# Second pass of the ViT block: residual added in place in h, stores taken from h, and the last pairs' residual moved to the vector engine with their own semaphore

A Trainium2 kernel in raw Bass, reviewed for correctness before it was run.

## The reference

~~~python
import numpy as np
import jax
import jax.numpy as jnp
def _softmax(x, axis=-1):
    return jax.nn.softmax(x, axis=axis)
def _gelu(x):
    return jax.nn.gelu(x, approximate=True)
def _silu(x):
    return jax.nn.silu(x)
def _sigmoid(x):
    return jax.nn.sigmoid(x)
def _layernorm(x, axis=-1, eps=1e-05):
    m = jnp.mean(x, axis=axis, keepdims=True)
    v = jnp.var(x, axis=axis, keepdims=True)
    return (x - m) / jnp.sqrt(v + eps)
def _scatter_add(tgt, idx, src, axis=0):
    return tgt.at[idx].add(src)
def _segment_sum(src, seg, n):
    return jax.ops.segment_sum(src, seg, n)
kernel_name = 'mk_vit_tower_cls_d1_tok_img1024_r4_0a2d14'
def setup_inputs(seed: int=0):
    np.random.seed(seed)
    _w = jnp.asarray
    def _rec_inputs():
        import jax
        import jax.numpy as jnp
        _rk = jax.random.key(seed)
        x = -0.00016672 + 0.999947 * jax.random.normal(jax.random.fold_in(_rk, 1), (64, 3, 96, 96), jnp.float32)
        cls_tok = 0.02 * jax.random.normal(jax.random.fold_in(_rk, 5), (1, 1, 256), jnp.float32)
        return (x, cls_tok)
    x, cls_tok = _rec_inputs()
    def _L0_tok_setup():
        import jax, jax.numpy as jnp
        import numpy as np
        P = 16
        DIM = 256
        CH = 3
        H = W_IMG = 96
        BATCH = 64
        PATCH_DIM = CH * P * P
        def positional_embedding(dim):
            d = dim // 2
            w = jnp.power(10000.0 * jnp.ones(d, dtype=jnp.float32), 2.0 * jnp.arange(d, dtype=jnp.float32) / d)
            sin = jnp.sin(w)
            cos = jnp.cos(w)
            return jnp.stack([sin, cos], axis=1).reshape(-1)
        key = jax.random.key(seed)
        k1, k2, k3 = jax.random.split(key, 3)
        x = jax.random.normal(k1, (BATCH, CH, H, W_IMG), dtype=jnp.float32)
        W = jax.random.normal(k2, (DIM, PATCH_DIM), dtype=jnp.float32) * (1.0 / np.sqrt(PATCH_DIM))
        b = jax.random.normal(k3, (DIM,), dtype=jnp.float32) * 0.02
        return {'x': x, 'W': W, 'b': b}
    _L0_tok_all = _L0_tok_setup()
    _L0_tok_in = {k: v for k, v in _L0_tok_all.items() if k in ('W', 'b')}
    del _L0_tok_all
    def _L0_attn_setup():
        import jax, jax.numpy as jnp
        import numpy as np
        B, T, C = (4, 512, 256)
        NUM_HEADS = 16
        OUT_DIM = 256
        HEAD_DIM = OUT_DIM // NUM_HEADS
        key = jax.random.key(seed)
        kx, kk, kq, kv, kp = jax.random.split(key, 5)
        return {'x': jax.random.normal(kx, (B, T, C), dtype=jnp.float32), 'W_key': jax.random.normal(kk, (OUT_DIM, C), dtype=jnp.float32), 'W_query': jax.random.normal(kq, (OUT_DIM, C), dtype=jnp.float32), 'W_value': jax.random.normal(kv, (OUT_DIM, C), dtype=jnp.float32), 'W_proj': jax.random.normal(kp, (OUT_DIM, OUT_DIM), dtype=jnp.float32)}
    _L0_attn_all = _L0_attn_setup()
    _L0_attn_in = {k: v for k, v in _L0_attn_all.items() if k in ('W_key', 'W_query', 'W_value', 'W_proj')}
    del _L0_attn_all
    def _L0_ffn_setup():
        import jax, jax.numpy as jnp
        import numpy as np
        FP8_MAX = 448.0
        def quant_fp8(x):
            amax = jnp.max(jnp.abs(x)).astype(jnp.float32)
            scale = jnp.minimum(FP8_MAX / jnp.maximum(amax, 1e-12), FP8_MAX)
            x_fp8 = jnp.clip(x * scale, -FP8_MAX, FP8_MAX).astype(jnp.float8_e4m3fn)
            return (x_fp8, 1.0 / scale)
        key = jax.random.key(seed)
        k1, k2, k3 = jax.random.split(key, 3)
        B, S, IN, OUT = (4, 2048, 256, 256)
        input = jax.random.normal(k1, (B, S, IN), dtype=jnp.float32)
        bound = 1.0 / np.sqrt(IN)
        weight = jax.random.uniform(k2, (OUT, IN), dtype=jnp.float32, minval=-bound, maxval=bound)
        bias = jax.random.uniform(k3, (OUT,), dtype=jnp.float32, minval=-bound, maxval=bound)
        return {'input': input, 'weight': weight, 'bias': bias}
    _L0_ffn_all = _L0_ffn_setup()
    _L0_ffn_in = {k: v for k, v in _L0_ffn_all.items() if k in ('weight', 'bias')}
    del _L0_ffn_all
    return {'x': x, 'cls_tok': cls_tok, 'L0_tok_W': _L0_tok_in['W'], 'L0_tok_b': _L0_tok_in['b'], 'L0_attn_W_key': _L0_attn_in['W_key'], 'L0_attn_W_query': _L0_attn_in['W_query'], 'L0_attn_W_value': _L0_attn_in['W_value'], 'L0_attn_W_proj': _L0_attn_in['W_proj'], 'L0_ffn_weight': _L0_ffn_in['weight'], 'L0_ffn_bias': _L0_ffn_in['bias']}
def reference(x, cls_tok, L0_tok_W, L0_tok_b, L0_attn_W_key, L0_attn_W_query, L0_attn_W_value, L0_attn_W_proj, L0_ffn_weight, L0_ffn_bias):
    import jax
    import jax.numpy as jnp
    def _L0_tok_ref(x, W, b):
        import jax, jax.numpy as jnp
        import numpy as np
        P = 16
        DIM = 256
        CH = 3
        H = W_IMG = 96
        BATCH = 64
        PATCH_DIM = CH * P * P
        def positional_embedding(dim):
            d = dim // 2
            w = jnp.power(10000.0 * jnp.ones(d, dtype=jnp.float32), 2.0 * jnp.arange(d, dtype=jnp.float32) / d)
            sin = jnp.sin(w)
            cos = jnp.cos(w)
            return jnp.stack([sin, cos], axis=1).reshape(-1)
        n, c, h_full, w_full = x.shape
        h, w = (h_full // P, w_full // P)
        patches = x.reshape(n, c, h, P, w, P)
        patches = patches.transpose(0, 2, 4, 3, 5, 1)
        patches = patches.reshape(n, h * w, P * P * c)
        y = jnp.einsum('npd,ed->npe', patches, W) + b
        pos = positional_embedding(DIM)
        return y + pos
    def _L0_attn_ref(x, W_key, W_query, W_value, W_proj):
        import jax, jax.numpy as jnp
        import numpy as np
        B, T, C = (4, 512, 256)
        NUM_HEADS = 16
        OUT_DIM = 256
        HEAD_DIM = OUT_DIM // NUM_HEADS
        b, t, c = x.shape
        h, hd = (NUM_HEADS, HEAD_DIM)
        inv_sqrt_c = c ** (-0.5)
        def proj(W):
            return jnp.einsum('btc,oc->bto', x, W).reshape(b, t, h, hd).transpose(0, 2, 1, 3) * inv_sqrt_c
        k = proj(W_key)
        q = proj(W_query)
        v = proj(W_value)
        scores = jnp.einsum('bhqd,bhkd->bhqk', q, k) * hd ** (-0.5)
        causal = jnp.tril(jnp.ones((t, t), dtype=bool))
        scores = jnp.where(causal, scores, -jnp.inf)
        weight = jax.nn.softmax(scores, axis=-1)
        out = jnp.einsum('bhqk,bhkd->bhqd', weight, v)
        out = out.transpose(0, 2, 1, 3).reshape(b, t, h * hd)
        out = jnp.einsum('bto,po->btp', out, W_proj) * W_proj.shape[-1] ** (-0.5)
        return out
    def _L0_ffn_ref(input, weight, bias):
        import jax, jax.numpy as jnp
        import numpy as np
        FP8_MAX = 448.0
        def quant_fp8(x):
            amax = jnp.max(jnp.abs(x)).astype(jnp.float32)
            scale = jnp.minimum(FP8_MAX / jnp.maximum(amax, 1e-12), FP8_MAX)
            x_fp8 = jnp.clip(x * scale, -FP8_MAX, FP8_MAX).astype(jnp.float8_e4m3fn)
            return (x_fp8, 1.0 / scale)
        prev_shape = input.shape
        x2d = input.reshape(-1, weight.shape[1])
        w_fp8, w_scale = quant_fp8(weight)
        x_fp8, x_scale = quant_fp8(x2d)
        acc = jnp.matmul(x_fp8.astype(jnp.float32), w_fp8.astype(jnp.float32).T)
        out2d = (acc * (x_scale * w_scale) + bias).astype(jnp.bfloat16)
        out = out2d.reshape(*prev_shape[:-1], weight.shape[0]).astype(input.dtype)
        return out
    h = _L0_tok_ref(x, L0_tok_W, L0_tok_b)
    h = jnp.concatenate([jnp.broadcast_to(cls_tok, (h.shape[0], 1, h.shape[2])), h], axis=1)
    h = h + _L0_attn_ref(_layernorm(h, axis=-1), L0_attn_W_key, L0_attn_W_query, L0_attn_W_value, L0_attn_W_proj)
    h = h + _L0_ffn_ref(_layernorm(h, axis=-1), L0_ffn_weight, L0_ffn_bias)
    return h
_drawn_inputs = setup_inputs
def setup_inputs(seed=0):
    import zlib
    import numpy as np
    out = dict(_drawn_inputs(seed))
    spreads = {}
    factors = {'L0_tok_b': 2.744}
    for name, (base, spread) in spreads.items():
        noise = np.random.default_rng([zlib.crc32(name.encode()), seed]).standard_normal(out[name].shape)
        drawn = base * np.exp(spread * noise) if base else spread * noise
        out[name] = jnp.asarray(drawn.astype(out[name].dtype))
    for name, factor in factors.items():
        out[name] = (out[name] * factor).astype(out[name].dtype)
    return out
~~~

## The kernel before

This version passed the check below.

Parts that the change does not touch are left out, as marked.

~~~python
from contextlib import ExitStack
import concourse.bass as bass
from concourse import mybir
ACT = mybir.ActivationFunctionType
ALU = mybir.AluOpType
F32 = mybir.dt.float32
F32R = mybir.dt.float32r
BF16 = mybir.dt.bfloat16
F16 = mybir.dt.float16
I32 = mybir.dt.int32
AX_X = mybir.AxisListType.X
IMAGES, CHANNELS, SIDE, PATCH = 64, 3, 96, 16
DIM, HEADS = 256, 16
HEAD = DIM // HEADS
TOKENS = 1 + (SIDE // PATCH) ** 2
PER_GROUP = 3
ROWS = PER_GROUP * TOKENS
GROUPS = -(-IMAGES // PER_GROUP)
LAST_ROWS = (IMAGES - (GROUPS - 1) * PER_GROUP) * TOKENS
PATCH_DIM = CHANNELS * PATCH * PATCH
CHUNKS = PATCH_DIM // 128
HALVES = DIM // 128
EPS = 1e-5
FP8_MAX = 448.0
SCORE_SCALE = (DIM ** -0.5) ** 2 * HEAD ** -0.5
ONES = 1.0 / (DIM ** -0.5) ** 2
MASKED = -(2.0 ** 100)
MASK_ROW = 64
PAIRS = GROUPS // 2
AUX = MASK_ROW + TOKENS + PER_GROUP
VW = HEAD + 1
PARTS = 3
WARM_UP = 11
KEEP = 6
def vit_block(nc, x, w_tok, row_add, row_pos, w_q, w_k, w_v, w_proj, w_ffn, ffn_bias,
              ident, parity, aux_slots, mask_keys, aux_queries, out):
    with ExitStack() as ctx:
        def sb(name, shape, dt=F32):
            return ctx.enter_context(nc.sbuf_tensor(name, shape, dt))
        def sem(name):
            return ctx.enter_context(nc.semaphore(name))
# ... lines 42 to 61 left out
        warm = sb("warm", [128, 4 * ROWS], BF16)
        h = sb("h", [ROWS, GROUPS, DIM])
        normed = sb("normed", [ROWS, GROUPS, DIM])
        group_amax = sb("group_amax", [ROWS, GROUPS])
        x_sb = [sb(f"x_sb{p}", [128, CHUNKS, ROWS]) for p in range(2)]
        x_high = [sb(f"x_high{p}", [128, CHUNKS, ROWS], F32R) for p in range(2)]
# ... lines 68 to 86 left out
        probs_high = sb("probs_high", [ROWS, HEADS, ROWS], F16)
        probs_low = sb("probs_low", [ROWS, HEADS, ROWS], F16)
        weighted = sb("weighted", [ROWS, HEADS, VW])
        inv_sum = sb("inv_sum", [ROWS, HEADS])
        attn = sb("attn", [ROWS, HEADS, HEAD])
        attn_high = sb("attn_high", [128, HALVES, ROWS], F32R)
        attn_low = sb("attn_low", [128, HALVES, ROWS], F32R)
        amax_col = sb("amax_col", [128, 2])
        amax_all = sb("amax_all", [128, 2])
        amax_inv = sb("amax_inv", [128, 2])
        fp8_scale = sb("fp8_scale", [128, 2])
        fp8_unscale = sb("fp8_unscale", [128, 2])
        unscale = sb("unscale", [128, 1])
        w_t = sb("w_t", [128, HALVES * DIM])
        w_magic = sb("w_magic", [128, HALVES * DIM])
        w_sum = sb("w_sum", [128, HALVES * DIM])
        w_fp8 = sb("w_fp8", [128, HALVES, DIM], BF16)
        y_scaled = [sb(f"y_scaled{p}", [ROWS, 2 * DIM]) for p in range(2)]
        y_magic = [sb(f"y_magic{p}", [ROWS, 2 * DIM]) for p in range(2)]
        y_sum = [sb(f"y_sum{p}", [ROWS, 2 * DIM]) for p in range(2)]
        y_fp8 = [sb(f"y_fp8{p}", [ROWS, 2, DIM], BF16) for p in range(2)]
        y_fp8_t = [sb(f"y_fp8_t{p}", [128, 4, 112], BF16) for p in range(2)]
        ffn = [sb(f"ffn{p}", [ROWS, 2, DIM], BF16) for p in range(2)]
        result = [sb(f"result{p}", [ROWS, 2, DIM]) for p in range(2)]
        bank = [ctx.enter_context(nc.psum_tensor(f"bank{b}", [128, 512], F32)) for b in range(4)]
        scores = [ctx.enter_context(nc.psum_tensor(f"scores{b}", [128, 2, 512], F32)) for b in range(2)]
        x_loaded = [sem(f"x_loaded{p}") for p in range(2)]
        w_tok_loaded = [sem(f"w_tok_loaded{part}") for part in range(2)]
        row_terms_loaded = sem("row_terms_loaded")
        masks_loaded = sem("masks_loaded")
        consts_loaded = sem("consts_loaded")
        qk_weights_loaded, v_weights_loaded = sem("qk_weights_loaded"), sem("v_weights_loaded")
        ln_high_ready = sem("ln_high_ready")
        qk_weights_high, qk_weights_ready = sem("qk_weights_high"), sem("qk_weights_ready")
        late_weights_loaded = sem("late_weights_loaded")
        w_ffn_loaded = sem("w_ffn_loaded")
        row_add_ready = sem("row_add_ready")
        w_high_ready, w_low_ready = sem("w_high_ready"), sem("w_low_ready")
        x_high_ready, x_low_ready = sem("x_high_ready"), sem("x_low_ready")
        q_high_ready, q_low_ready, v_high_ready, v_rest_ready, v_middle_ready, v_parts_ready, probs_low_ready, pv_summed = [
            sem(n) for n in ("q_high_ready", "q_low_ready", "v_high_ready", "v_rest_ready", "v_middle_ready", "v_parts_ready", "probs_low_ready", "pv_summed")]
        ln_low_ready, attn_low_ready, v_weights_high, v_weights_ready, proj_weights_high, proj_weights_ready, warm_ready = [
            sem(n) for n in ("ln_low_ready", "attn_low_ready", "v_weights_high", "v_weights_ready", "proj_weights_high", "proj_weights_ready", "warm_ready")]
        h_kept, h2_kept = sem("h_kept"), sem("h2_kept")
        pool_consts = sem("pool_consts")
        zeroed = sem("zeroed")
        k_high_ready = sem("k_high_ready")
        masks_ready = sem("masks_ready")
        ident_ready = sem("ident_ready")
        tok_done, h_added, stats_done, aggr_done, eps_added, rstd_ready, ln_ready = [
            sem(n) for n in ("tok_done", "h_added", "stats_done", "aggr_done", "eps_added", "rstd_ready", "ln_ready")]
        t1_done, q_done, k_done, v_done, q_copied, k_copied, v_copied = [
            sem(n) for n in ("t1_done", "q_done", "k_done", "v_done", "q_copied", "k_copied", "v_copied")]
        scores_done, max_ready, mt_done, shift_high, shift_ready, shifted_done, exp_done = [
            sem(n) for n in ("scores_done", "max_ready", "mt_done", "shift_high", "shift_ready", "shifted_done", "exp_done")]
        pv_done, sum_inverted, attn_ready, t2_done, t2_copied, proj_done, h2_added = [
            sem(n) for n in ("pv_done", "sum_inverted", "attn_ready", "t2_done", "t2_copied", "proj_done", "h2_added")]
        stats2_done, aggr2_done, eps2_added, rstd2_ready, normed_ready, amax_ready = [
            sem(n) for n in ("stats2_done", "aggr2_done", "eps2_added", "rstd2_ready", "normed_ready", "amax_ready")]
        col_ready, amax_spread, amax_reduced = [sem(n) for n in ("col_ready", "amax_spread", "amax_reduced")]
        scale_step, w_step, w_ready, x_scale_ready = [
            sem(n) for n in ("scale_step", "w_step", "w_ready", "x_scale_ready")]
        y_scaled_done, y_exponent, y_magic_done, y_summed, y_rounded = [
            sem(n) for n in ("y_scaled_done", "y_exponent", "y_magic_done", "y_summed", "y_rounded")]
        y_turned, y_t_copied, ffn_done, ffn_ready, result_ready = [
            sem(n) for n in ("y_turned", "y_t_copied", "ffn_done", "ffn_ready", "result_ready")]
        stored = [sem(f"stored{p}") for p in range(2)]
        def groups(n):
            return min(n, GROUPS) if isinstance(n, int) else n
        def wait(eng, semaphore, n):
            if not isinstance(n, int) or n > 0:
                eng.wait_ge(semaphore, n)
        def rows_of(g):
            return LAST_ROWS if isinstance(g, int) and g == GROUPS - 1 else ROWS
        def runs(i, lead):
            return not isinstance(i, int) or 0 <= i + lead < GROUPS
        def pass_one(eng, step, after={}):
            for i in range(-4, 2):
                step(i, i % 4)
                if i in after:
                    after[i]()
            with eng.Fori(2, GROUPS - 7, 4) as i:
                for k in range(4):
                    step(i + k if k else i, (2 + k) % 4)
            for i in range(GROUPS - 4, GROUPS + 2):
                step(i, i % 4)
        def pass_two(eng, step):
            for u in range(5):
                step(u, u % 2)
            with eng.Fori(5, PAIRS - 3, 2) as u:
                step(u, 1)
                step(u + 1, 0)
            for u in range(PAIRS - 2, PAIRS):
                step(u, u % 2)
        SLOT_HEAD = [(half * 8 + (2 * b + j) * 2 + e) for b in range(2) for j in range(2) for half in range(2) for e in range(2)]
        out_rows = out.rearrange("b t d -> (b t) d")
        block = ctx.enter_context(nc.Block())
        @block.sync
        def _(sp):
            sp.dma_start(x_sb[0][:, :, :], x[0]).then_inc(x_loaded[0], 16)
            for part in range(2):
                cs = slice(part * CHUNKS // 2, (part + 1) * CHUNKS // 2)
                sp.dma_start(w_tok_sb[:, cs, :], w_tok[:, cs, :]).then_inc(w_tok_loaded[part], 16)
            sp.dma_start(x_sb[1][:, :, :], x[1]).then_inc(x_loaded[1], 16)
            sp.dma_start(row_add_sb[:, :], row_add).then_inc(row_terms_loaded, 16)
            sp.dma_start(row_pos_sb[:, :], row_pos).then_inc(row_terms_loaded, 16)
            sp.dma_start(ident_sb[:, :], ident).then_inc(consts_loaded, 16)
            sp.dma_start(parity_sb[:, :], parity).then_inc(consts_loaded, 16)
            sp.dma_start(w_q_sb[:, :, :], w_q).then_inc(qk_weights_loaded, 16)
            sp.dma_start(w_k_sb[:, :, :], w_k).then_inc(qk_weights_loaded, 16)
            sp.dma_start(w_v_sb[:, :, :], w_v).then_inc(v_weights_loaded, 16)
            sp.dma_start(aux_queries_sb[:, :], aux_queries).then_inc(masks_loaded, 16)
            sp.dma_start(aux_slots_sb[:, :], aux_slots).then_inc(masks_loaded, 16)
            sp.dma_start(mask_keys_sb[:, :], mask_keys).then_inc(masks_loaded, 16)
            def load_patches(g, p):
                sp.wait_ge(x_low_ready, g - 1)
                sp.dma_start(x_sb[p][:, :, :], x[g]).then_inc(x_loaded[p], 16)
            load_patches(2, 0)
            sp.dma_start(w_ffn_sb[:, :, :], w_ffn).then_inc(w_ffn_loaded, 16)
            sp.dma_start(w_proj_sb[:, :, :], w_proj).then_inc(late_weights_loaded, 16)
            sp.dma_start(ffn_bias_sb[:, :], ffn_bias).then_inc(late_weights_loaded, 16)
            load_patches(3, 1)
            with sp.Fori(4, GROUPS - 1, 2) as g:
                load_patches(g, 0)
                load_patches(g + 1, 1)
            def store(u, p):
                sp.wait_ge(result_ready, u + 1)
                if not isinstance(u, int) or u + 1 < PAIRS:
                    for k in range(2):
                        sp.dma_start(out_rows[bass.ds((u * 2 + k) * ROWS, ROWS), :],
                                     result[p][:, k, :]).then_inc(stored[p], 16)
                else:
                    sp.dma_start(out_rows[2 * u * ROWS:(2 * u + 1) * ROWS, :], result[p][:, 0, :]).then_inc(stored[p], 16)
                    sp.dma_start(out_rows[(GROUPS - 1) * ROWS:IMAGES * TOKENS, :],
                                 result[p][0:LAST_ROWS, 1, :]).then_inc(stored[p], 16)
            pass_two(sp, store)
            sp.wait_ge(stored[0], 6 * 32)
            sp.wait_ge(stored[1], 5 * 32)
        @block.tensor
        def _(pe):
            def turn_layernorms(g):
                pe.wait_ge(ln_ready, g + 2)
                wait(pe, attn_low_ready, g - 2)
                for e in range(2):
                    n = rows_of(g + e)
                    for c in range(HALVES):
                        at = (c * 2 + e) * 112
                        mm = pe.transpose(bank[0][:, at:at + n], ln[e][0:n, c * 128:(c + 1) * 128], ident_sb[0:n, 0:n])
                mm.then_inc(t1_done, 2)
            def turn_max(g):
                n = rows_of(g)
                pe.wait_ge(max_ready, 2 * g + 2)
                pe.transpose(scores[1][0:HEADS, 0, 0:n], row_max[0:n, :], ident_sb[0:n, 0:n]).then_inc(mt_done, 1)
            def patches(g, p):
                n = rows_of(g)
                if isinstance(g, int) and g == 0:
                    return first_patches(n)
                pe.wait_ge(x_low_ready, g + 1)
                if p == 0:
                    wait(pe, k_copied, g)
                else:
                    pe.wait_ge(h_added, g)
                products = [(x_high[p], w_tok_high), (x_high[p], w_tok_low), (x_low[p], w_tok_high)]
# ... lines 250 to 254 left out
            def first_patches(n):
                pe.wait_ge(x_high_ready, 1)
                for k, (xs, ws) in enumerate([(x_high[0], w_tok_high), (x_low[0], w_tok_high), (x_high[0], w_tok_low)]):
                    if k == 1:
                        pe.wait_ge(x_low_ready, 1)
                    for c in range(CHUNKS):
                        if k != 1 and c % (CHUNKS // 2) == 0:
                            pe.wait_ge(w_high_ready if k == 0 else w_low_ready, 1 + c // (CHUNKS // 2))
                        mm = pe.matmul(bank[2][0:n, 0:DIM], xs[:, c, 0:n], ws[:, c, :],
                                       start=(c == 0 and k == 0), stop=(c == CHUNKS - 1 and k == 2))
                mm.then_inc(tok_done, 1)
            def weighted_values(g, p, banks):
                n = rows_of(g)
                pe.wait_ge(v_parts_ready, g + 1)
                for b, out_bank in banks:
                    pe.wait_ge(probs_low_ready, 2 * g + 1 + b)
                    if b == 0:
                        pe.wait_ge(v_copied, groups(g + 2))
                    else:
                        pe.wait_ge(ln_low_ready, groups(g + 3))
                    for s in range(8):
# ... lines 276 to 281 left out
            def project(g, w_high, w_low, b, done, part):
                products = [(w_high, ln_high), (w_low, ln_high), (w_high, ln_low)]
                for half in range(HALVES):
                    for k, (ws, ls) in enumerate(products):
                        if (k == 2) == (part == 1) or part is None:
                            for c in range(HALVES):
                                mm = pe.matmul(bank[b][:, half * 2 * ROWS:(half + 1) * 2 * ROWS],
# ... lines 289 to 293 left out
            def keys(g, part):
                if part == 0:
                    pe.wait_ge(ln_high_ready, groups(g + 2))
                    pe.wait_ge(h_added, groups(g + 2))
                else:
                    pe.wait_ge(ln_low_ready, groups(g + 2))
                project(g, w_k_high, w_k_low, 2, k_done, part)
# ... lines 301 to 303 left out
            def values(g, p):
                n = rows_of(g)
                if isinstance(g, int) and g == 0:
                    pe.wait_ge(v_weights_ready, 1)
                pe.wait_ge(ln_low_ready, g + 1)
# ... lines 309 to 324 left out
            def shifted_scores(g, q):
                n = rows_of(g)
                if isinstance(g, int) and g == 0:
                    pe.wait_ge(masks_ready, 3)
                pe.wait_ge(shift_ready, g + 1)
# ... lines 330 to 345 left out
            def output_projection(g):
                n = rows_of(g)
                if isinstance(g, int) and g == 0:
                    pe.wait_ge(proj_weights_ready, 1)
                pe.wait_ge(attn_low_ready, g + 1)
# ... lines 351 to 357 left out
            def plain_scores(g, p):
# ... lines 359 to 361 left out
                for b in range(2):
                    if b == 1 and p == 1 and runs(g, 1):
                        turn_layernorms(g + 1)
                    if b == 1 and isinstance(g, int) and g == 1:
                        keep_busy(bank[1], 2)
                    wait(pe, exp_done, 2 * g - 1 + b)
# ... lines 368 to 380 left out
            PV_FIRST, PV_SECOND = ((0, 3),), ((1, 0),)
            def step(i, q):
                p = q % 2
                tail = isinstance(i, int) and i + 2 >= GROUPS
                if p == 0:
                    if runs(i, 2):
                        patches(i + 2, 0)
                    if tail and i < GROUPS:
                        keep_busy(bank[2], 5)
                    if runs(i, -1):
# ... lines 391 to 394 left out
                    if runs(i, 0):
                        turn_max(i)
                    if isinstance(i, int) and i == 0:
                        keep_busy(bank[0], 4)
                    if runs(i, 3):
                        patches(i + 3, 1)
                else:
                    if runs(i, -1):
                        weighted_values(i - 1, 0, PV_FIRST)
                        if tail:
                            keep_busy(bank[2], 4)
                    if isinstance(i, int) and i == -1:
                        keep_busy(scores[1][:, 0, :], 3)
                    if runs(i, 1):
                        keys(i + 1, 0)
                    if isinstance(i, int) and i == -1:
                        keep_busy(scores[1][:, 0, :], 3)
                    if runs(i, -1):
# ... lines 413 to 417 left out
                    if runs(i, 1):
                        queries(i + 1)
                if tail and i <= GROUPS:
                    keep_busy(bank[2], 9)
                if runs(i, -1):
# ... lines 423 to 425 left out
                if runs(i, 1):
                    values(i + 1, 1 - p)
                if isinstance(i, int) and i == GROUPS:
                    keep_busy(bank[2], 4)
                if runs(i, -1):
                    output_projection(i - 1)
                if isinstance(i, int) and i == -2:
                    pe.wait_ge(consts_loaded, 32)
                    keep_busy(scores[1][:, 0, :], 16)
                    turn_layernorms(0)
                if isinstance(i, int) and i == -1:
                    spread_amax(0, 128)
                    pe.wait_ge(masks_ready, 2)
# ... lines 439 to 475 left out
        def _(act):
            def round_patches(g, p):
                n = rows_of(g)
                act.wait_ge(x_loaded[p], (g // 2 + 1) * 16 if isinstance(g, int) else (g + 2 - p) * 8)
                wait(act, tok_done, g - 1)
                act.activation(x_high[p][:, :, 0:n], x_sb[p][:, :, 0:n], ACT.Copy).then_inc(x_high_ready, 1)
# ... lines 482 to 518 left out
            def step(i, q):
# ... lines 520 to 522 left out
                if runs(i, 4):
                    round_patches(i + 4, p)
                if isinstance(i, int) and i == -1:
                    convert_masks()
                if p == 1 and runs(i, 1):
# ... lines 528 to 571 left out
        def _(pool):
# ... lines 573 to 577 left out
            for whole in (h, normed):
                pool.memset(whole[:, GROUPS - 1:GROUPS, :], 0.0).then_inc(zeroed, 1)
            pool.memset(group_amax[:, GROUPS - 1:GROUPS], 0.0).then_inc(zeroed, 1)
            pool.wait_ge(zeroed, 5)
            for p in range(2):
                pool.memset(v_parts[p][:, :, 0, HEAD:VW], ONES).then_inc(pool_consts, 1)
            pool.wait_ge(pool_consts, 4)
            def inverse_deviation(g, q, aggr, added, ready):
                n = rows_of(g)
                pool.wait_ge(aggr, g + 1)
                pool.tensor_tensor(var_eps[q][0:n, :], mean_var[q][0:n, 1:2], eps_col[0:n, :], ALU.add).then_inc(added, 1)
                pool.wait_ge(added, g + 1)
                pool.tensor_tensor(rstd[q][0:n, :], var_eps[q][0:n, :], minus_half[0:n, :], ALU.pow).then_inc(ready, 1)
# ... lines 591 to 614 left out
            def step(i, q):
# ... lines 616 to 618 left out
                if p == 0 and runs(i, 2):
                    inverse_deviation(i + 2, 0, aggr_done, eps_added, rstd_ready)
                late = isinstance(i, int) and i == -2
                if runs(i, 4) and not late:
                    low_patches(i + 4, p)
                if runs(i, -2):
                    inverse_deviation(i - 2, 1, aggr2_done, eps2_added, rstd2_ready)
                if p == 0 and runs(i, 3):
                    inverse_deviation(i + 3, 0, aggr_done, eps_added, rstd_ready)
                if late:
                    low_patches(i + 4, p)
                if p == 1 and runs(i, 1):
                    low_queries(i + 1, (q + 1) % 4 // 2, 0)
                if runs(i, 0):
                    low_probs(i)
                if p == 1 and runs(i, 1):
                    low_queries(i + 1, (q + 1) % 4 // 2, 1)
            def low_projection_weights():
                pool.wait_ge(proj_weights_high, 1)
                pool.tensor_tensor(w_proj_low[:, :, :], w_proj_sb[:, :, :], w_proj_high[:, :, :].bitcast(F32),
                                   ALU.subtract).then_inc(proj_weights_ready, 1)
            pass_one(pool, step, {-1: low_projection_weights})
            def round_pair(u, p):
                pool.wait_ge(y_summed, u + 1)
                wait(pool, y_turned, u - 1)
                pool.tensor_tensor(y_fp8[p][:, :, :].rearrange("p g d -> p (g d)"), y_sum[p][:, :], y_magic[p][:, :],
                                   ALU.subtract).then_inc(y_rounded, 1)
            def add_residual(u, p):
                pool.wait_ge(ffn_ready, u + 1)
                wait(pool, stored[p], (u // 2) * 32 if isinstance(u, int) else (u - p) * 16)
                pool.tensor_tensor(result[p][:, :, :], ffn[p][:, :, :], h[:, bass.ds(u * 2, 2), :], ALU.add).then_inc(result_ready, 1)
            def round_and_add(u, p):
                round_pair(u, p)
                if not isinstance(u, int) or u > 2:
                    add_residual(u - 3, 1 - p)
            pool.wait_ge(h2_kept, GROUPS)
            pass_two(pool, round_and_add)
            add_residual(PAIRS - 3, (PAIRS - 3) % 2)
        @block.vector
        def _(dve):
            def high_max(g):
                n = rows_of(g)
                dve.wait_ge(mt_done, g + 1)
                wait(dve, shifted_done, 2 * g)
                dve.tensor_copy(aux_bf[0:HEADS, 0:n], scores[1][0:HEADS, 0, 0:n]).then_inc(shift_high, 1)
            def low_max(g):
                n = rows_of(g)
                dve.wait_ge(shift_high, g + 1)
                dve.tensor_tensor(aux_bf[32:32 + HEADS, 0:n], scores[1][0:HEADS, 0, 0:n], aux_bf[0:HEADS, 0:n],
                                  ALU.subtract).then_inc(shift_ready, 1)
            def low_layernorms(g):
                dve.wait_ge(ln_high_ready, groups(g + 2))
                src = bank[0][:, 0:448].rearrange("p (c e t) -> p c e t", c=2, e=2)[:, :, :, 0:ROWS]
                dve.tensor_tensor(ln_low[:, :, :, :], src, ln_high[:, :, :, :].bitcast(F32),
                                  ALU.subtract).then_inc(ln_low_ready, 2)
            def low_attention(g):
                n = rows_of(g)
                dve.wait_ge(t2_copied, g + 1)
                dve.tensor_tensor(attn_low[:, :, 0:n], bank[0][:, 0:224].rearrange("p (c t) -> p c t", c=2)[:, :, 0:n],
                                  attn_high[:, :, 0:n].bitcast(F32), ALU.subtract).then_inc(attn_low_ready, 1)
            def tokens(g):
                n = rows_of(g)
                dve.wait_ge(tok_done, g + 1)
                wait(dve, ln_ready, g)
                dve.tensor_tensor(tok[0][0:n, :], bank[2][0:n, 0:DIM], row_add_sb[0:n, :], ALU.add).then_inc(h_added, 1)
            def token_statistics(g):
                n = rows_of(g)
                dve.wait_ge(row_add_ready, 1)
                dve.wait_ge(h_added, g + 1)
                dve.tensor_copy(h[0:n, bass.ds(g, 1), :].rearrange("p g d -> p (g d)"), tok[0][0:n, :]).then_inc(h_kept, 1)
                dve.bn_stats(stats[0][0:n, :], tok[0][0:n, :]).then_inc(stats_done, 1)
                dve.wait_ge(row_add_ready, 1)
                dve.wait_ge(stats_done, g + 1)
                dve.bn_aggr(mean_var[0][0:n, :], stats[0][0:n, :]).then_inc(aggr_done, 1)
            def layernorm(g, p):
                n = rows_of(g)
                dve.wait_ge(rstd_ready, g + 1)
                wait(dve, t1_done, g if p == 0 else g - 1)
                dve.tensor_scalar(ln[p][0:n, :], tok[0][0:n, :], mean_var[0][0:n, 0:1], rstd[0][0:n, 0:1],
                                  ALU.subtract, ALU.mult).then_inc(ln_ready, 1)
# ... lines 699 to 728 left out
            def add_attention(g):
# ... lines 730 to 732 left out
                wait(dve, normed_ready, g)
                hg = h[0:n, bass.ds(g, 1), :].rearrange("p g d -> p (g d)")
                dve.tensor_tensor(tok[1][0:n, :], bank[1][0:n, 0:DIM], hg, ALU.add).then_inc(h2_added, 1)
            def second_statistics(g):
                n = rows_of(g)
                hg = h[0:n, bass.ds(g, 1), :].rearrange("p g d -> p (g d)")
                dve.wait_ge(row_add_ready, 1)
                dve.wait_ge(h2_added, g + 1)
# ... lines 741 to 745 left out
            def second_layernorm(g):
                n = rows_of(g)
                dve.wait_ge(rstd2_ready, g + 1)
                ng = normed[0:n, bass.ds(g, 1), :].rearrange("p g d -> p (g d)")
                dve.tensor_scalar(ng, tok[1][0:n, :], mean_var[1][0:n, 0:1], rstd[1][0:n, 0:1], ALU.subtract, ALU.mult).then_inc(normed_ready, 1)
                dve.wait_ge(normed_ready, g + 1)
                dve.tensor_reduce(group_amax[0:n, bass.ds(g, 1)], ng, AX_X, ALU.max, apply_absolute_value=True).then_inc(amax_ready, 1)
            def sum_parts(g, b):
                n = rows_of(g)
# ... lines 755 to 758 left out
                for f in range(2):
                    ins = dve.tensor_reduce(dst[:, f], src[:, f * 4:(f + 1) * 4], AX_X, ALU.add)
                ins.then_inc(pv_summed, 1)
            def invert_sums(g):
# ... lines 763 to 772 left out
            def step(i, q):
                p = q % 2
                if p == 0:
# ... lines 776 to 798 left out
                    if runs(i, -2):
                        second_layernorm(i - 2)
                    if isinstance(i, int) and i == -2:
                        low_part(w_k_sb, w_k_high, w_k_low, qk_weights_high, 1, qk_weights_ready)
                    if runs(i, 3):
                        layernorm(i + 3, 1)
                else:
                    if runs(i, -1):
                        sum_parts(i - 1, 0)
# ... lines 808 to 823 left out
                    if runs(i, -2):
                        second_layernorm(i - 2)
                if isinstance(i, int) and i in inside:
                    inside[i]()
                if runs(i, -1):
# ... lines 829 to 856 left out
            def low_tok_weights():
# ... lines 858 to 862 left out
                dve.wait_ge(row_terms_loaded, 32)
                dve.tensor_tensor(row_add_sb[:, :], row_add_sb[:, :], row_pos_sb[:, :], ALU.add).then_inc(row_add_ready, 1)
                dve.wait_ge(row_add_ready, 1)
            def largest_weight():
# ... lines 867 to 882 left out
            def quantize_weights():
# ... lines 884 to 886 left out
                fp8_magic(w_magic[:, :], w_step)
                dve.wait_ge(w_step, 4)
                dve.tensor_tensor(w_sum[:, :], w_t[:, :], w_magic[:, :], ALU.add).then_inc(w_step, 1)
                dve.wait_ge(w_step, 5)
                dve.tensor_tensor(w_fp8[:, :, :].rearrange("p c d -> p (c d)"), w_sum[:, :], w_magic[:, :],
                                  ALU.subtract).then_inc(w_ready, 1)
            def scale_pair(u, p):
                wait(dve, y_summed, u - 1)
                dve.tensor_scalar(y_scaled[p][:, :], normed[:, bass.ds(u * 2, 2), :].rearrange("p g d -> p (g d)"),
                                  fp8_scale[0:ROWS, 1:2], FP8_MAX, ALU.mult, ALU.min).then_inc(y_scaled_done, 1)
            def exponents(u, p):
                dve.wait_ge(y_scaled_done, u + 1)
                wait(dve, y_rounded, u - 1)
                fp8_exponent(y_magic[p][:, :], y_scaled[p][:, :], y_exponent)
            def magic_numbers(u, p):
                dve.wait_ge(y_exponent, u + 1)
                fp8_magic(y_magic[p][:, :], y_magic_done)
            def add_magic(u, p):
                dve.wait_ge(y_magic_done, u + 1)
                dve.scalar_tensor_tensor(out=y_sum[p][:, :], in0=y_scaled[p][:, :], scalar=-FP8_MAX,
                                         in1=y_magic[p][:, :], op0=ALU.max, op1=ALU.add).then_inc(y_summed, 1)
            def add_bias(u, p):
                dve.wait_ge(ffn_done, u + 1)
                wait(dve, result_ready, u - 1)
                dve.scalar_tensor_tensor(out=ffn[p][:, :, :], in0=scores[p][0:ROWS, 0, :].rearrange("p (g d) -> p g d", g=2),
                                         scalar=unscale[0:ROWS, 0:1],
                                         in1=ffn_bias_sb[:, :].rearrange("p (o d) -> p o d", o=1).to_broadcast([ROWS, 2, DIM]),
                                         op0=ALU.mult, op1=ALU.add).then_inc(ffn_ready, 1)
            inside = {-1: spread_largest_weight, 0: scale_weights, 1: quantize_weights}
            pass_one(dve, step, {-4: low_tok_weights, -2: largest_weight})
            dve.wait_ge(amax_ready, GROUPS)
            dve.tensor_reduce(amax_col[0:ROWS, 1:2], group_amax[:, :], AX_X, ALU.max).then_inc(col_ready, 1)
            spread_amax(1, ROWS)
            make_scale(1)
            scale_pair(0, 0)
            exponents(0, 0)
            scale_pair(1, 1)
            magic_numbers(0, 0)
            invert_scale(1)
            add_magic(0, 0)
            dve.wait_ge(scale_step, 8)
            dve.tensor_tensor(unscale[:, :], fp8_unscale[:, 1:2], fp8_unscale[:, 0:1], ALU.mult).then_inc(x_scale_ready, 1)
            def round_and_add_bias(u, p):
                peeled = isinstance(u, int)
                if not peeled or u + 1 < PAIRS:
                    exponents(u + 1, 1 - p)
                if not peeled or u + 2 < PAIRS:
                    scale_pair(u + 2, p)
                if not peeled or u + 1 < PAIRS:
                    magic_numbers(u + 1, 1 - p)
                if not peeled or u > 1:
                    add_bias(u - 2, p)
                if not peeled or u + 1 < PAIRS:
                    add_magic(u + 1, 1 - p)
            pass_two(dve, round_and_add_bias)
            for u in range(PAIRS - 2, PAIRS):
                p = u % 2
                add_bias(u, p)
                dve.wait_ge(ffn_ready, u + 1)
                dve.wait_ge(stored[p], u // 2 * 32)
                dve.wait_ge(result_ready, u)
                dve.tensor_tensor(result[p][:, :, :], ffn[p][:, :, :], h[:, 2 * u:2 * u + 2, :], ALU.add).then_inc(result_ready, 1)
def _positions(np):
    d = DIM // 2
    power = (2.0 * np.arange(d, dtype=np.float32) / np.float32(d)).astype(np.float64)
    w = np.power(10000.0, power).astype(np.float32).astype(np.float64)
    return np.stack([np.sin(w), np.cos(w)], axis=1).reshape(-1).astype(np.float32)
def _aux_tables(np):
    t, img = np.arange(ROWS) % TOKENS, np.arange(ROWS) // TOKENS
    slots = np.zeros((MASK_ROW, HEADS), np.float32)
    mask_keys = np.zeros((AUX, ROWS), np.float32)
    queries = np.zeros((AUX, ROWS), np.float32)
    for s in range(HEADS):
        slots[[s, 32 + s], s] = -1.0
    for r in range(TOKENS):
        mask_keys[MASK_ROW + r, t == r] = 1.0
        queries[MASK_ROW + r, t < r] = MASKED
    for n in range(PER_GROUP):
        mask_keys[MASK_ROW + TOKENS + n, img == n] = 1.0
        queries[MASK_ROW + TOKENS + n, img != n] = MASKED
    return slots, mask_keys, queries
def kernel(**inputs):
    import numpy as np
    import concourse.bacc as bacc
    from concourse.bass_utils import run_bass_kernel_spmd
    a = {name: np.asarray(v) for name, v in inputs.items()}
    n = SIDE // PATCH
    patches = a["x"].reshape(IMAGES, CHANNELS, n, PATCH, n, PATCH).transpose(0, 2, 4, 3, 5, 1)
    rows = np.zeros((IMAGES, TOKENS, PATCH_DIM), np.float32)
    rows[:, 1:] = patches.reshape(IMAGES, TOKENS - 1, PATCH_DIM)
    rows = np.concatenate([rows, rows[:GROUPS * PER_GROUP - IMAGES]])
    x = np.stack([rows[g * PER_GROUP:(g + 1) * PER_GROUP].reshape(ROWS, CHUNKS, 128).transpose(2, 1, 0) for g in range(GROUPS)])
    def by_chunk(w):
        return np.ascontiguousarray(w.T.reshape(-1, 128, w.shape[0]).transpose(1, 0, 2))
    row_add = np.tile(a["L0_tok_b"], (ROWS, 1))
    row_add[::TOKENS] = a["cls_tok"][0, 0]
    row_pos = np.tile(_positions(np), (ROWS, 1))
    row_pos[::TOKENS] = 0.0
    parity = np.zeros((128, 2), np.float32)
    for e in range(2):
        parity[(np.arange(128) // HEAD) % 2 == e, e] = SCORE_SCALE
    aux_slots, mask_keys, aux_queries = _aux_tables(np)
    arrays = {
# ... lines 990 to 992 left out
        "w_ffn": by_chunk(a["L0_ffn_weight"]), "ffn_bias": np.tile(a["L0_ffn_bias"], (ROWS, 1)),
# ... lines 994 to 998 left out
    for name in arrays:
        arrays[name] = np.ascontiguousarray(arrays[name])
        args.append(nc.dram_tensor(name, arrays[name].shape, mybir.dt.from_np(arrays[name].dtype), kind="ExternalInput").ap())
    args.append(nc.dram_tensor("out", (IMAGES, TOKENS, DIM), F32, kind="ExternalOutput").ap())
# ... lines 1003 to 1005 left out
~~~

## The change

The change drops the two `result` staging buffers. The FFN residual is added straight into `h`, and the sync engine stores each group from there, so no compute engine has to wait for a store before reusing a buffer. The vector engine now takes the residual of the last three pairs, from `BY_POOL` on, and signals them on `last_results`, so that `result_ready` has GpSimd as its only producer. One `stored` semaphore counts all output DMAs and is waited on once at the end.

~~~diff
--- before.py
+++ after.py
@@ -106,9 +106,8 @@
         y_sum = [sb(f"y_sum{p}", [ROWS, 2 * DIM]) for p in range(2)]
         y_fp8 = [sb(f"y_fp8{p}", [ROWS, 2, DIM], BF16) for p in range(2)]
         y_fp8_t = [sb(f"y_fp8_t{p}", [128, 4, 112], BF16) for p in range(2)]
         ffn = [sb(f"ffn{p}", [ROWS, 2, DIM], BF16) for p in range(2)]
-        result = [sb(f"result{p}", [ROWS, 2, DIM]) for p in range(2)]
         bank = [ctx.enter_context(nc.psum_tensor(f"bank{b}", [128, 512], F32)) for b in range(4)]
         scores = [ctx.enter_context(nc.psum_tensor(f"scores{b}", [128, 2, 512], F32)) for b in range(2)]
         x_loaded = [sem(f"x_loaded{p}") for p in range(2)]
         w_tok_loaded = [sem(f"w_tok_loaded{part}") for part in range(2)]
@@ -149,9 +148,9 @@
         y_scaled_done, y_exponent, y_magic_done, y_summed, y_rounded = [
             sem(n) for n in ("y_scaled_done", "y_exponent", "y_magic_done", "y_summed", "y_rounded")]
         y_turned, y_t_copied, ffn_done, ffn_ready, result_ready = [
             sem(n) for n in ("y_turned", "y_t_copied", "ffn_done", "ffn_ready", "result_ready")]
-        stored = [sem(f"stored{p}") for p in range(2)]
+        last_results, stored = sem("last_results"), sem("stored")
         def groups(n):
             return min(n, GROUPS) if isinstance(n, int) else n
         def wait(eng, semaphore, n):
             if not isinstance(n, int) or n > 0:
@@ -177,8 +176,9 @@
                 step(u, 1)
                 step(u + 1, 0)
             for u in range(PAIRS - 2, PAIRS):
                 step(u, u % 2)
+        BY_POOL = PAIRS - 3
         SLOT_HEAD = [(half * 8 + (2 * b + j) * 2 + e) for b in range(2) for j in range(2) for half in range(2) for e in range(2)]
         out_rows = out.rearrange("b t d -> (b t) d")
         block = ctx.enter_context(nc.Block())
         @block.sync
@@ -209,20 +209,21 @@
             with sp.Fori(4, GROUPS - 1, 2) as g:
                 load_patches(g, 0)
                 load_patches(g + 1, 1)
             def store(u, p):
-                sp.wait_ge(result_ready, u + 1)
-                if not isinstance(u, int) or u + 1 < PAIRS:
-                    for k in range(2):
+                if isinstance(u, int) and u >= BY_POOL:
+                    sp.wait_ge(last_results, u - BY_POOL + 1)
+                else:
+                    sp.wait_ge(result_ready, u + 1)
+                for k in range(2):
+                    if isinstance(u, int) and 2 * u + k == GROUPS - 1:
+                        sp.dma_start(out_rows[(GROUPS - 1) * ROWS:IMAGES * TOKENS, :],
+                                     h[0:LAST_ROWS, GROUPS - 1, :]).then_inc(stored, 16)
+                    else:
                         sp.dma_start(out_rows[bass.ds((u * 2 + k) * ROWS, ROWS), :],
-                                     result[p][:, k, :]).then_inc(stored[p], 16)
-                else:
-                    sp.dma_start(out_rows[2 * u * ROWS:(2 * u + 1) * ROWS, :], result[p][:, 0, :]).then_inc(stored[p], 16)
-                    sp.dma_start(out_rows[(GROUPS - 1) * ROWS:IMAGES * TOKENS, :],
-                                 result[p][0:LAST_ROWS, 1, :]).then_inc(stored[p], 16)
+                                     h[:, bass.ds(u * 2 + k, 1), :].rearrange("p g d -> p (g d)")).then_inc(stored, 16)
             pass_two(sp, store)
-            sp.wait_ge(stored[0], 6 * 32)
-            sp.wait_ge(stored[1], 5 * 32)
+            sp.wait_ge(stored, GROUPS * 16)
         @block.tensor
         def _(pe):
             def turn_layernorms(g):
                 pe.wait_ge(ln_ready, g + 2)
@@ -644,17 +645,16 @@
                 pool.tensor_tensor(y_fp8[p][:, :, :].rearrange("p g d -> p (g d)"), y_sum[p][:, :], y_magic[p][:, :],
                                    ALU.subtract).then_inc(y_rounded, 1)
             def add_residual(u, p):
                 pool.wait_ge(ffn_ready, u + 1)
-                wait(pool, stored[p], (u // 2) * 32 if isinstance(u, int) else (u - p) * 16)
-                pool.tensor_tensor(result[p][:, :, :], ffn[p][:, :, :], h[:, bass.ds(u * 2, 2), :], ALU.add).then_inc(result_ready, 1)
+                hu = h[:, bass.ds(u * 2, 2), :]
+                pool.tensor_tensor(hu, ffn[p][:, :, :], hu, ALU.add).then_inc(result_ready, 1)
             def round_and_add(u, p):
                 round_pair(u, p)
                 if not isinstance(u, int) or u > 2:
                     add_residual(u - 3, 1 - p)
             pool.wait_ge(h2_kept, GROUPS)
             pass_two(pool, round_and_add)
-            add_residual(PAIRS - 3, (PAIRS - 3) % 2)
         @block.vector
         def _(dve):
             def high_max(g):
                 n = rows_of(g)
@@ -906,9 +906,12 @@
                 dve.scalar_tensor_tensor(out=y_sum[p][:, :], in0=y_scaled[p][:, :], scalar=-FP8_MAX,
                                          in1=y_magic[p][:, :], op0=ALU.max, op1=ALU.add).then_inc(y_summed, 1)
             def add_bias(u, p):
                 dve.wait_ge(ffn_done, u + 1)
-                wait(dve, result_ready, u - 1)
+                if isinstance(u, int) and u - 2 >= BY_POOL:
+                    dve.wait_ge(last_results, u - 2 - BY_POOL + 1)
+                else:
+                    wait(dve, result_ready, u - 1)
                 dve.scalar_tensor_tensor(out=ffn[p][:, :, :], in0=scores[p][0:ROWS, 0, :].rearrange("p (g d) -> p g d", g=2),
                                          scalar=unscale[0:ROWS, 0:1],
                                          in1=ffn_bias_sb[:, :].rearrange("p (o d) -> p o d", o=1).to_broadcast([ROWS, 2, DIM]),
                                          op0=ALU.mult, op1=ALU.add).then_inc(ffn_ready, 1)
@@ -938,15 +941,14 @@
                     add_bias(u - 2, p)
                 if not peeled or u + 1 < PAIRS:
                     add_magic(u + 1, 1 - p)
             pass_two(dve, round_and_add_bias)
-            for u in range(PAIRS - 2, PAIRS):
-                p = u % 2
-                add_bias(u, p)
+            for u in range(BY_POOL, PAIRS):
+                if u > BY_POOL:
+                    add_bias(u, u % 2)
                 dve.wait_ge(ffn_ready, u + 1)
-                dve.wait_ge(stored[p], u // 2 * 32)
-                dve.wait_ge(result_ready, u)
-                dve.tensor_tensor(result[p][:, :, :], ffn[p][:, :, :], h[:, 2 * u:2 * u + 2, :], ALU.add).then_inc(result_ready, 1)
+                dve.tensor_tensor(h[:, 2 * u:2 * u + 2, :], ffn[u % 2][:, :, :], h[:, 2 * u:2 * u + 2, :],
+                                  ALU.add).then_inc(last_results, 1)
 def _positions(np):
     d = DIM // 2
     power = (2.0 * np.arange(d, dtype=np.float32) / np.float32(d)).astype(np.float64)
     w = np.power(10000.0, power).astype(np.float32).astype(np.float64)
~~~

## The check

The check is the build for the chip, then a run in the instruction-level simulator with its race detector on. The run must end, and the outputs must be finite and agree with the reference within bounds. The ways it can end:

A. it passes
B. a data race: two accesses to the same memory (SBUF, PSUM or DRAM) that nothing orders, a PSUM bank conflict among them
C. a semaphore race: a wait that different increments can meet, or an increment or clear that is not ordered with a wait and can change what the wait sees
D. deadlock or hang: instructions wait on each other for ever, whether the build finds the cycle, the simulator stops, or the run times out
E. NaN or inf turns up in an output or on the way
F. wrong values: finite, but they differ from the reference by more than the check allows
G. a read of memory that was never written or still holds another tile's data, or an access out of bounds
H. the build refuses the kernel: no space, an operand or instruction that the hardware rules do not allow, or a check of the builder such as low-precision accumulation
I. the chip stops the program with an error

## The review, before the run

Numbers: `GROUPS` = 22, `PAIRS` = 11, `BY_POOL` = 8, `ROWS` = 111, `LAST_ROWS` = 37.

**Trips of `pass_two`.** `range(5)` gives u = 0..4 as Python ints. `Fori(5, PAIRS - 3, 2)` runs with 5 and 7, and its body calls `step(u, 1)` and `step(u + 1, 0)`, so it covers 5, 6, 7 and 8 as loop expressions. `range(PAIRS - 2, PAIRS)` gives ints 9 and 10.

**`result_ready` increments.** Only `add_residual` on GpSimd still increments it.
- Ints 3 and 4 call `add_residual` for pairs 0 and 1.
- The loop handles pairs 2..5.
- Ints 9 and 10 handle pairs 6 and 7.
- The trailing `add_residual(PAIRS - 3, ...)` is deleted.

The total is 8. The vector tail `for u in range(BY_POOL, PAIRS)` handles pairs 8, 9 and 10 and increments `last_results` three times.

**`result_ready` waits on the sync engine (least trust).** `store` chooses its semaphore with `if isinstance(u, int) and u >= BY_POOL`. Pair 8 is stored by the loop's second trip, as `u + 1` with u = 7. That is not an int, so it takes the `else` branch: `sp.wait_ge(result_ready, u + 1)` waits for 9. The semaphore stops at 8.

Pair 8's completion arrives on `last_results`, which this trip never looks at. Before the change, GpSimd's trailing `add_residual(8)` supplied the ninth increment. The split at `BY_POOL` therefore falls one pair inside the loop, where the Python test cannot see it. The sync engine stops there, pairs 8 to 10 are never stored, and `sp.wait_ge(stored, GROUPS * 16)` is never reached. The other engines run out of work, because nothing on them waits for a store any more.

**`add_bias` waits.** The loop covers pairs 3..6 and waits on `result_ready` up to 5. Pair 8 comes from int trip 10 and waits for 7. Pair 9 waits for 8, which is reachable. Pair 10 takes `last_results` >= 1, which the tail supplies after pair 8. These are safe, and each orders the reuse of `ffn[p]` after its reader two pairs earlier.

**In-place writes to `h`.** GpSimd waits `h2_kept` >= 22 before the pass. The vector tail is ordered behind that through `result_ready` and the `ffn_ready` wait. Each pair has its own columns. Input and output patterns coincide exactly.

**Stores reading `h`.** Each store waits for its pair's add, and nobody writes those columns afterwards. No store needs to protect a reuse, so dropping the intermediate `stored` waits is sound.

**`stored` count.** 22 DMAs of 16 give 352, equal to `GROUPS * 16`. The single wait asks for the full total, so partial completions cannot satisfy it.

**Shapes and rows.** The last group stores `h[0:LAST_ROWS, GROUPS - 1, :]` into 37 rows. Its other rows were zeroed by GpSimd at the start, so the 111-row add reads written memory. `bass.ds(u * 2 + k, 1)` with the rearrange gives a 111 × 256 source, matching the DRAM slice. A runtime SBUF offset in a DMA source is new here and carries a small build risk.

**Numerics.** The operands and the operation of each residual add are unchanged. The result is written to fp32 `h` instead of fp32 `result`.

Chances: A 3%, B 2%, C 1%, D 90%, E 0.5%, F 1%, G 0.5%, H 2%, I 0%.

Forecast: D

## The result

The version deadlocked.

~~~text
DeadlockException: Deadlock detected!
simulate(): machine quiescent with 5 timeline(s) still parked — deadlock:
  core 0 I-3688: parked on SemWait { wait: SyncWait { sync_type: semaphore, id: 97, ant_name: Some("barrier_Pool_Activation_PE_DVE_SP_release"), wait_mode: sem_ge_imm, wait_value: Some(1), wait_reg: None }, receive_overhead_ns: 4 }
  core 0 I-3690: parked on SemWait { wait: SyncWait { sync_type: semaphore, id: 97, ant_name: Some("barrier_Pool_Activation_PE_DVE_SP_release"), wait_mode: sem_ge_imm, wait_value: Some(1), wait_reg: None }, receive_overhead_ns: 12 }
  core 0 I-3692: parked on SemWait { wait: SyncWait { sync_type: semaphore, id: 97, ant_name: Some("barrier_Pool_Activation_PE_DVE_SP_release"), wait_mode: sem_ge_imm, wait_value: Some(1), wait_reg: None }, receive_overhead_ns: 11 }
  core 0 I-3696: parked on SemWait { wait: SyncWait { sync_type: semaphore, id: 96, ant_name: Some("barrier_Pool_Activation_PE_DVE_SP_gather"), wait_mode: sem_ge_imm, wait_value: Some(4), wait_reg: None }, receive_overhead_ns: 8 }
  core 0 I-3704: parked on SemWait { wait: SyncWait { sync_type: semaphore, id: 191, ant_name: Some("result_ready"), wait_mode: sem_ge_reg, wait_value: None, wait_reg: Some("SP_tmp_149") }, receive_overhead_ns: 0 }
  The program has branches, so an instruction said to be still to come may never run.
  Core 0: SP is stuck at I-3704 (FusedRegOps, just before kernel.py:222): result_ready (Sem191) is 8 and must be >= 9. Everything found on this core that adds to it has run; PL I-2727 (TensorTensor, kernel.py:650) is the last in program order.
  Core 0: DVE is stuck at I-3692 (EventSemaphore, just after kernel.py:949): barrier_Pool_Activation_PE_DVE_SP_release (Sem97) is 0 and must be >= 1. PL I-3697 (EventSemaphore) would add 4, but comes 1 instruction after I-3696, where PL is stuck.
  Core 0: PL is stuck at I-3696 (EventSemaphore, just after kernel.py:650): barrier_Pool_Activation_PE_DVE_SP_gather (Sem96) is 3 and must be >= 4. SP I-3693 (Drain, just after kernel.py:219) would add 1, but comes 13 instructions after I-3704, where SP is stuck.
  Core 0: PE is stuck at I-3690 (EventSemaphore, just after kernel.py:460): barrier_Pool_Activation_PE_DVE_SP_release (Sem97) is 0 and must be >= 1. PL I-3697 (EventSemaphore) would add 4, but comes 1 instruction after I-3696, where PL is stuck.
  Core 0: ACT is stuck at I-3688 (EventSemaphore, just after kernel.py:540): barrier_Pool_Activation_PE_DVE_SP_release (Sem97) is 0 and must be >= 1. PL I-3697 (EventSemaphore) would add 4, but comes 1 instruction after I-3696, where PL is stuck.
~~~

## The repair

A later version passed the same check. Against the failing version:

~~~diff
--- before.py
+++ after.py
@@ -164,24 +164,24 @@
                 step(i, i % 4)
                 if i in after:
                     after[i]()
             with eng.Fori(2, GROUPS - 7, 4) as i:
                 for k in range(4):
                     step(i + k if k else i, (2 + k) % 4)
             for i in range(GROUPS - 4, GROUPS + 2):
                 step(i, i % 4)
         def pass_two(eng, step):
-            for u in range(5):
+            for u in range(4):
                 step(u, u % 2)
-            with eng.Fori(5, PAIRS - 3, 2) as u:
-                step(u, 1)
-                step(u + 1, 0)
-            for u in range(PAIRS - 2, PAIRS):
+            with eng.Fori(4, PAIRS - 4, 2) as u:
+                step(u, 0)
+                step(u + 1, 1)
+            for u in range(PAIRS - 3, PAIRS):
                 step(u, u % 2)
         BY_POOL = PAIRS - 3
         SLOT_HEAD = [(half * 8 + (2 * b + j) * 2 + e) for b in range(2) for j in range(2) for half in range(2) for e in range(2)]
         out_rows = out.rearrange("b t d -> (b t) d")
         block = ctx.enter_context(nc.Block())
         @block.sync
         def _(sp):
             sp.dma_start(x_sb[0][:, :, :], x[0]).then_inc(x_loaded[0], 16)
             for part in range(2):
~~~

## Why

The fault is a mismatch between a Python-time test and the shape of the loop. `store` picks its semaphore with `if isinstance(u, int) and u >= BY_POOL`, where `BY_POOL = PAIRS - 3` is 8. Whether pair 8 satisfies that test depends on `pass_two`, which the change did not touch.

In the failing version `pass_two` peels 0 to 4 and runs `with eng.Fori(5, PAIRS - 3, 2) as u:` at 5 and 7. It then peels 9 and 10. The second trip's `step(u + 1, 0)` is pair 8, and there `u` is a loop expression, not an int. `store` therefore takes the `else` branch and waits for `result_ready` >= 9.

Only `add_residual` on GpSimd now increments `result_ready`. `round_and_add` calls it for `u - 3` when `u` is 3 to 10, which is pairs 0 to 7, so there are eight increments. The kernel before had a ninth in `add_residual(PAIRS - 3, (PAIRS - 3) % 2)`, and two more from the vector tail. The change deleted the ninth and moved the vector tail's increments to `last_results`. The tool reports exactly this: "result_ready (Sem191) is 8 and must be >= 9. Everything found on this core that adds to it has run".

In code order, SP's wait for pair 8 comes before its stores of pairs 9 and 10, its final wait on `stored`, and its part in the closing barrier. GpSimd's last increment comes before GpSimd's closing barrier. The vector's three adds also come before the vector's closing barrier.

So this is not a cycle. SP waits for an increment that no instruction will make. GpSimd then waits at the barrier for SP's arrival ("is 3 and must be >= 4"). PE, ACT and DVE wait for GpSimd's release.

The repair changes only `pass_two`. It peels 0 to 3, runs `Fori(4, PAIRS - 4, 2)` at 4 and 6 to cover 4 to 7, and peels 8 to 10. Pair 8 is now an int, so `store` waits for `last_results` >= 1, the increment made after the vector adds pair 8.

The decisive line is `for u in range(PAIRS - 3, PAIRS):`, together with the loop bound that stops before 8. The shorter first peel leaves an even number of pairs for a step of 2. The swapped slots `step(u, 0)` and `step(u + 1, 1)` follow from the even start. No line of the repair is unrelated.

This cures the fault: the store now waits on the semaphore of the instruction that writes its bytes. GpSimd's count is still eight, for pairs 0 to 7, and `add_bias` still finds its waits met.

Two other edits would end the wait and be wrong; neither was run. Lowering the wait to 8 would leave the store unordered with the vector's add. Restoring the deleted GpSimd call would run pair 8's add, now in place in `h`, a second time, unordered with the vector's.

The failing run never reached the stores of pairs 8 to 10, so it does not show those are correct. The repaired version's pass covers them.

## On a chip

The harm would be the same on a chip: SP's wait for 9 can never be met by eight increments, so the kernel would hang and the execute would time out. This rests on the code's counts and on the Trainium skill's "Debugging Trainium Hangs", which names unsatisfiable semaphore waits as a usual cause of kernel hangs. No chip run is shown.

## The review in hindsight

The review was right, and its forecast matched the tool's numbers. Three steps decided it. It listed which pairs `pass_two` delivers as ints and which as loop expressions. It counted `add_residual` calls trip by trip to reach eight. It then evaluated the branch in `store` for pair 8: "That is not an int, so it takes the `else` branch".

It also checked the same kind of test in `add_bias`. There pairs 8 and 9 need only 7 and 8 of `result_ready`, and pair 10, the first to reach `last_results`, comes from the Python tail as an int. That isolated the fault to the sync engine.

It predicted that the other engines would finish their work. The report shows this: DVE is parked "just after kernel.py:949", GpSimd "just after kernel.py:650", both at the closing barrier. One sentence is too broad: "Each store waits for its pair's add" does not hold for pair 8, as the review's own paragraph on `store` shows.

## What to carry to other kernels

When a helper branches on a test of the form `isinstance(u, int) and u >= BY_POOL`, list which iterations arrive as ints and which as loop expressions, and check that no iteration at or past the branch's threshold arrives as a loop expression. When a change splits one semaphore's producers over two, recount the total of each and compare it with the largest value any trip waits for. In a deadlock report with many engines parked at a closing barrier, look for the engine that has not arrived and the semaphore it still waits on.
